# A change to a kernel

A Trainium2 kernel in raw Bass for eight cores. Each change is traced through the code before it is run; then its result is given, and at the end why.

## The inputs

From the reference program:

~~~python
kernel_name = 'mk_adj_preln_d2_adj_r2_28f679'
~~~

The reference program's inputs, by name, type and shape, before any split over the cores:

~~~text
x: float32 [3327, 512]
adj: float32 [3327, 3327]
L0_gnn_weight: float32 [512, 512]
L0_gnn_bias: float32 [512]
L1_gnn_rel_pair_index: int32 [10000, 2]
L1_gnn_Wq: float32 [512, 512]
L1_gnn_bq: float32 [512]
L1_gnn_Wk: float32 [512, 512]
L1_gnn_bk: float32 [512]
~~~

## The kernel

This version passes the check below. Parts that the changes do not touch are left out, as marked.

~~~python
from contextlib import ExitStack
import concourse.bass as bass
import concourse.mybir as mybir
import numpy as np
ALU = mybir.AluOpType
ACT = mybir.ActivationFunctionType
AX = mybir.AxisListType
F32 = mybir.dt.float32
F16 = mybir.dt.float16
BF16 = mybir.dt.bfloat16
I32 = mybir.dt.int32
U32 = mybir.dt.uint32
CORES = 8
P = 128
BANK = 512
N, D = 3327, 512
C = D // P
T = -(-N // P)
NP = T * P
R = -(-N // CORES)
BLOCKS = [(b, min(P, R - b)) for b in range(0, R, P)]
FIRST_ROWS = [min(c * R, N - R) for c in range(CORES)]
HEADS = 8
DK = D // HEADS
PAIRS = 10000
EPS = 1e-5
PARTS = 4
PART_ROWS = P // PARTS
PART_COLS = D // PARTS
assert BLOCKS[-1][1] == PART_ROWS
MASKED = 1e30
SELF_SCORE = 1e-7
GROUP = P
GROUPS = NP // GROUP
H_SCALE = 8.0
ADJ_SCALE = 256.0
G_SCALE = 0.5
W_SCALE = 64.0
def spans(sizes):
    firsts = [sum(sizes[:k]) for k in range(len(sizes))]
    return list(zip(firsts, sizes)), [k for k, n in enumerate(sizes) for _ in range(n)]
LOADS, LOAD_OF = spans([1] * 8 + [2] * 9)
STEPS, STEP_OF = spans([1] * 8 + [2] * 9)
COUNTS = {9: (0, 2), 10: (2, 2), 11: (4, 2), 13: (6, 2), 14: (8, 2)}
LATE_COUNTS = [(10, 9), (19, 2), (21, 5)]
CHUNKS = [*COUNTS.values(), *LATE_COUNTS]
DIRECT = 2
AHEAD = [[], [3], [4], [5], [6], [7], [8], []] + [[s] for s in range(9, len(STEPS))] + [[]]
RING = 8
H_RING = 4
WARM_UP = 16
W_LOAD = 11
W_STEP = 11
W_OPS = 2
assert (len(STEPS) - W_STEP) * W_OPS == 3 * C
assert all(sum(n for _, n in parts) == T for parts in (LOADS, STEPS, CHUNKS))
def gnn_kernel(nc, dram):
    with ExitStack() as ctx:
        own = {
            "x1": ctx.enter_context(nc.sbuf_tensor("x1_own", [P, len(BLOCKS), D], F32)),
            "h2": ctx.enter_context(nc.sbuf_tensor("h2_own", [P, len(BLOCKS), D], F32)),
            "x1_last": ctx.enter_context(nc.sbuf_tensor("x1_last", [P, PART_COLS], F32)),
            "h2_last": ctx.enter_context(nc.sbuf_tensor("h2_last", [P, PART_COLS], F32)),
            "rstd": ctx.enter_context(nc.sbuf_tensor("rstd_own", [P, len(BLOCKS)], F32)),
            "flag": ctx.enter_context(nc.sbuf_tensor("flag", [1, 1], I32)),
        }
        psum = ctx.enter_context(nc.psum_tensor("psum", [P, 8, BANK], F32))
        own["h2_acc"] = [psum[:, bank, :] for bank in (2, 3, C)]
        stored = [ctx.enter_context(nc.semaphore(f"stored{b}")) for b in range(len(BLOCKS))]
        flag_made = ctx.enter_context(nc.semaphore("flag_made"))
        unpacked = ctx.enter_context(nc.semaphore("unpacked"))
        h2_kept = ctx.enter_context(nc.semaphore("h2_kept"))
        engines = (nc.sync, nc.gpsimd, nc.scalar, nc.vector, nc.tensor)
        finish_rows = own_rows(nc, dram, own, psum, stored, flag_made, ctx)
        for engine in engines:
            engine.br("rows_end")
        with nc.body("general_path"):
            for engine in engines:
                for b in range(len(BLOCKS)):
                    engine.wait_ge(stored[b], 16)
            last = len(BLOCKS) - 1
            for b in range(last):
                nc.vector.tensor_scalar(own["h2"][:, b, :], own["h2_acc"][b], own["rstd"][:, b:b + 1], None, ALU.mult)
            ins = nc.vector.tensor_scalar(own["h2_last"][:], own["h2_last"][:], own["rstd"][:, last:], None, ALU.mult)
            ins.then_inc(h2_kept, 1)
            for engine in engines:
                engine.wait_ge(h2_kept, 1)
            for name in ("x1", "h2"):
                for q in range(PARTS):
                    nc.sync.dma_start(own[name][0:PART_ROWS, len(BLOCKS) - 1, q * PART_COLS:(q + 1) * PART_COLS],
                                      own[name + "_last"][q * PART_ROWS:(q + 1) * PART_ROWS, :]).then_inc(unpacked, 16)
            for engine in engines:
                engine.wait_ge(unpacked, 16 * 2 * PARTS)
            with ExitStack() as full:
                h2_all = full.enter_context(nc.sbuf_tensor("h2_all", [P, T, D], F32))
                kT = full.enter_context(nc.sbuf_tensor("kT", [P, C, NP], F32))
# ... lines 97 to 101 left out
        for engine in engines:
            engine.wait_ge(flag_made, 1)
        ones_found = nc.values_load(own["flag"][0:1, 0:1], min_val=0, max_val=2 * P * T * R,
                                     skip_runtime_bounds_check_because="it is a sum over elements of adj")
        for engine in engines:
            engine.br_cond(ones_found > 0, "general_path", "rows_done")
        nc.switch_bb("rows_done")
        for b in range(len(BLOCKS)):
            nc.sync.wait_ge(stored[b], 16)
def own_rows(nc, dram, own, psum, stored, flag_made, ctx):
    with ExitStack() as buffers:
        def sb(name, shape, dt):
            return buffers.enter_context(nc.sbuf_tensor(name, shape, dt))
        def sem(name):
            return ctx.enter_context(nc.semaphore(name))
# ... lines 117 to 125 left out
        w_raw = sb("w_raw", [P, C, D], F32)
        w_hi = sb("w_hi", [P, C, D], F16)
        w_lo = sb("w_lo", [P, C, D], F16)
        bias = sb("bias", [P, D], F32)
        rows_out = sb("rows_out", [P, len(BLOCKS) - 1, D], F32)
        x1_last, h2_last = own["x1_last"], own["h2_last"]
        bias_last = sb("bias_last", [P, PART_COLS], F32)
        rows_last = sb("rows_last", [P, PART_COLS], F32)
        spread_last = sb("spread_last", [P, 6], F32)
        own_part = sb("own_part", [P, PARTS, 6], F32)
        spread_parts = sb("spread_parts", [P, PARTS + 1, 6], F32)
        same_row = sb("same_row", [P, P], F32)
        SETS = T + len(BLOCKS)
        bn6 = sb("bn6", [P, SETS, 2, 6], F32)
        mv = sb("mv", [P, SETS, 2], F32)
        turn = sb("turn", [P, T, 2], F32)
        rstd = sb("rstd", [P, T], F32)
        line = sb("line", [P, T, 2], F32)
        minus_mean = sb("minus_mean", [P, len(BLOCKS)], F32)
        rstd_own = own["rstd"]
        minus_half = sb("minus_half", [P, max(n for _, n in STEPS)], F32)
        zeros = sb("zeros", [P, D], F16)
        sign = sb("sign", [P, max(n for _, n in CHUNKS), R], BF16)
        ones_seen = sb("ones_seen", [P, len(CHUNKS)], F32)
        ones_of_row = sb("ones_of_row", [P, 1], F32)
        ones = sb("ones", [P, 1], F32)
        minus_limit = sb("minus_limit", [P, 1], F32)
        g_acc = [psum[:, c, 0:R] for c in range(C)]
        h32 = [psum[:, C + k, :] for k in range(H_RING)]
        flag_acc = psum[0:1, 0, 0:1]
        h2_acc = own["h2_acc"]
        LAST = len(BLOCKS) - 1
        ROW_ORDER = [0, LAST, *range(1, LAST)]
        PLACE = {b: k for k, b in enumerate(ROW_ORDER)}
        HALF_COLS = [slice(0, D // 2), slice(D // 2, D)]
        HALF_ROWS = [slice(0, R // 2), slice(R // 2, R)]
        last_product = psum[:, C + LAST, 0:PART_COLS]
        spread_acc = psum[:, 1, 0:(PARTS + 1) * 6]
        def part(q):
            return slice(q * PART_ROWS, (q + 1) * PART_ROWS), slice(q * PART_COLS, (q + 1) * PART_COLS)
        def product(b):
            return psum[:, C + b, :]
        x_in = [sem(f"x_in{g}") for g in range(len(LOADS))]
        adj_in = [sem(f"adj_in{g}") for g in range(len(LOADS))]
        w_in = sem("w_in")
        bias_in = sem("bias_in")
        last_in = sem("last_in")
        part_zeroed = sem("part_zeroed")
        own_part_made = sem("own_part_made")
        same_row_made = sem("same_row_made")
        parts_spread = sem("parts_spread")
        parts_joined = sem("parts_joined")
        constants = sem("constants")
        zeros_made = sem("zeros_made")
        spread_done = sem("spread_done")
        var_done = sem("var_done")
        eps_zeroed = sem("eps_zeroed")
        eps_laid = sem("eps_laid")
        scale_laid = sem("scale_laid")
        mean_turned = sem("mean_turned")
# ... lines 186 to 196 left out
        g_lo_made = sem("g_lo_made")
# ... lines 198 to 201 left out
        product_done = sem("product_done")
        link = sem("dve_link")
        h2_made = sem("h2_made")
        rows_made = [sem(f"rows_made{b}") for b in range(len(BLOCKS))]
        act_counted = sem("act_counted")
        act_warm = sem("act_warm")
        last_done = sem("last_done")
        ones_summed = sem("ones_summed")
        ones_total = sem("ones_total")
        def load_first_x(engine, half):
            cols = HALF_COLS[half]
            engine.dma_start(x[:, 0, cols], dram["x_own"][:, 0, cols]).then_inc(x_in[0], 16)
        def load_first_adj(engine, half):
            cols = HALF_ROWS[half]
            engine.dma_start(adjT[:, 0, cols], dram["adjT_own"][:, 0, cols]).then_inc(adj_in[0], 16)
        def load_x(g):
            first, n = LOADS[g]
            nc.sync.dma_start(x[:, first:first + n, :], dram["x_own"][:, first:first + n, :]).then_inc(x_in[g], 16)
        def load_adj(g):
            first, n = LOADS[g]
            nc.sync.dma_start(adjT[:, first:first + n, :], dram["adjT_own"][:, first:first + n, :]
                              ).then_inc(adj_in[g], 16)
        def sync_loads(sp):
            load_first_x(sp, 0)
            load_first_adj(sp, 0)
            load_x(1)
            for g in range(1, len(LOADS)):
                if g + 1 < len(LOADS):
                    load_x(g + 1)
                load_adj(g)
                if g == W_LOAD:
                    sp.dma_start(w_raw[:], dram["w0"]).then_inc(w_in, 16)
            sp.dma_start(bias[:], dram["b0"].rearrange("(a d) -> a d", a=1).broadcast_to([P, D])
                         ).then_inc(bias_in, 16)
            for q in range(PARTS):
                of, cols = part(q)
                sp.dma_start(x1_last[of, :], dram["x_own"][0:PART_ROWS, LAST, cols]).then_inc(last_in, 16)
                sp.dma_start(bias_last[of, :], dram["b0"].rearrange("(a d) -> a d", a=1)[:, cols].broadcast_to(
                    [PART_ROWS, PART_COLS])).then_inc(last_in, 16)
        def sync_stores(sp):
            first, rows = BLOCKS[-1]
            sp.wait_ge(rows_made[LAST], 1)
            sp.dma_start(dram["out"][first:first + rows, :].rearrange("r (q j) -> q r j", q=PARTS), rows_last[:]
                         ).then_inc(stored[LAST], 16)
            for b, (first, rows) in enumerate(BLOCKS[:-1]):
                sp.wait_ge(rows_made[b], 1)
                sp.dma_start(dram["out"][first:first + rows, :], rows_out[0:rows, b, :]).then_inc(stored[b], 16)
        def scales(pool, s):
            t, n = STEPS[s]
            of = slice(t, t + n)
            pool.wait_ge(var_done, s + 1)
            nc.gpsimd.tensor_scalar(turn[:, of, 1], mv[:, of, 0], -H_SCALE, 1.0, ALU.mult, ALU.mult
                                    ).then_inc(mean_turned, 1)
            nc.gpsimd.tensor_tensor(rstd[:, of], mv[:, of, 1], minus_half[:, 0:n], ALU.pow).then_inc(rstd_done, 1)
            pool.wait_ge(mean_turned, s + 1)
            pool.wait_ge(rstd_done, s + 1)
            nc.gpsimd.tensor_tensor(line[:, of, :], turn[:, of, :],
                                    rstd[:, of].rearrange("p (n a) -> p n a", a=1).broadcast_to([P, n, 2]), ALU.mult
                                    ).then_inc(stat_done, 1)
        def row_scales(pool, b):
            pool.wait_ge(var_done, len(STEPS) + PLACE[b] + 1)
            if b < LAST:
                nc.gpsimd.tensor_scalar(minus_mean[:, b:b + 1], mv[:, T + b, 0:1], -1.0, 1.0, ALU.mult, ALU.mult
                                        ).then_inc(mean_turned, 1)
            nc.gpsimd.tensor_tensor(rstd_own[:, b:b + 1], mv[:, T + b, 1:2], minus_half[:, 0:1], ALU.pow
                                    ).then_inc(rstd_done, 1)
        def pool_tiles(pool):
            def split_weight(k, part):
                if part == 0:
                    pool.wait_ge(w_in, 16)
# ... lines 272 to 281 left out
            nc.gpsimd.memset(minus_half[:], -0.5).then_inc(half_made, 1)
            nc.gpsimd.memset(same_row[:], 0.0).then_inc(same_row_made, 1)
            for k, d in enumerate(range(1 - PARTS, PARTS)):
                pool.wait_ge(same_row_made, k + 1)
# ... lines 286 to 297 left out
            for b in range(LAST):
                nc.gpsimd.tensor_tensor(x1[:, b, :], x[:, b, :], bias[:], ALU.add).then_inc(bias_added, 1)
            pool.wait_ge(last_in, 16 * 2 * PARTS)
            nc.gpsimd.tensor_tensor(x1_last[:], x1_last[:], bias_last[:], ALU.add).then_inc(bias_added, 1)
        def pool_rows(pool):
            for b in ROW_ORDER:
                row_scales(pool, b)
        act_counts = [0]
        def count_ones(act, chunk):
            first, n = chunk
            if act_counts[0] > 0:
                act.wait_ge(act_counted, act_counts[0])
            k = CHUNKS.index(chunk)
            nc.scalar.activation(sign[:, 0:n, :], adjT[:, first:first + n, :], ACT.Sign, bias=minus_limit[:],
                                 accum_out=ones_seen[:, k:k + 1]).then_inc(act_counted, 1)
            act_counts[0] += 1
        def act_tiles(act):
            def make_h(t):
                act.wait_ge(stat_done, STEP_OF[t] + 1)
                if t >= H_RING:
                    act.wait_ge(h_lo_made, STEP_OF[t - H_RING] + 1)
                nc.scalar.activation(h32[t % H_RING], x[:, t, :], ACT.Relu, bias=line[:, t, 1:2],
                                     scale=line[:, t, 0:1]).then_inc(h_made, 1)
            def direct_h_high(t):
                act.wait_ge(stat_done, t + 1)
                nc.scalar.activation(h_hi[:, t, :], x[:, t, :], ACT.Relu, bias=line[:, t, 1:2],
                                     scale=line[:, t, 0:1]).then_inc(h_hi_made, 1)
            def ring_free(t, n):
                if t >= RING:
                    act.wait_ge(tile_used, STEP_OF[t + n - 1 - RING] + 1)
            def h_high(s):
                t, n = STEPS[s]
                ring_free(t, n)
                act.wait_ge(h_made, t + n)
                bank, slot = C + t % H_RING, t % RING
                nc.scalar.activation(h_hi[:, slot:slot + n, :], psum[:, bank:bank + n, :], ACT.Copy
                                     ).then_inc(h_hi_made, 1)
            def adj_high(s):
                t, n = STEPS[s]
                ring_free(t, n)
                for g in range(LOAD_OF[t], LOAD_OF[t + n - 1] + 1):
                    act.wait_ge(adj_in[g], 16 if g > 0 else 16 * len(HALF_ROWS))
                slot = t % RING
                nc.scalar.activation(a_hi[:, slot:slot + n, :], adjT[:, t:t + n, :], ACT.Copy,
                                     scale=ADJ_SCALE).then_inc(a_hi_made, 1)
            load_first_x(act, 1)
            load_first_adj(act, 1)
            act.wait_ge(constants, 1)
            nc.scalar.activation(sign[:, 0, 0:1], ones[:], ACT.Copy)
            adj_high(0)
            for t in range(DIRECT):
                direct_h_high(t)
                if t > 0:
                    adj_high(t)
                make_h(t)
            for s, (t, n) in enumerate(STEPS):
                if s >= DIRECT:
                    for k in range(t, t + n):
                        make_h(k)
                    adj_high(s)
                    h_high(s)
                if s in COUNTS:
                    count_ones(act, COUNTS[s])
            count_ones(act, LATE_COUNTS[0])
            for c in range(C):
                act.wait_ge(g_done, c + 1)
                nc.scalar.activation(g_hi[:, c, :], g_acc[c], ACT.Copy,
                                     scale=G_SCALE / (ADJ_SCALE * H_SCALE)).then_inc(g_hi_made, 1)
        def act_rows(act):
            act.wait_ge(act_counted, len(CHUNKS) - 2)
            nc.scalar.activation(sign[:, 0, 0:1], ones[:], ACT.Copy).then_inc(act_warm, 1)
            act.wait_ge(act_warm, 1)
            for b in range(LAST):
                if b + 1 < LAST:
                    count_ones(act, LATE_COUNTS[b + 1])
                act.wait_ge(mean_turned, len(STEPS) + b + 1)
                nc.scalar.activation(h2_acc[b], x1[:, b, :], ACT.Relu, bias=minus_mean[:, b:b + 1]).then_inc(h2_made, 1)
        def dve_tiles(dve):
            def x_spread(t):
                dve.wait_ge(x_in[LOAD_OF[t]], 16 if t > 0 else 16 * len(HALF_COLS))
                nc.vector.bn_stats(bn6[:, t, 0, :], x[:, t, :]).then_inc(spread_done, 1)
            def x_variances(s):
                first, n = STEPS[s]
                dve.wait_ge(spread_done, first + n)
                for k in range(first, first + n):
                    ins = nc.vector.bn_aggr(mv[:, k, :], bn6[:, k].rearrange("p a n -> p (a n)"))
                ins.then_inc(var_done, 1)
            def adj_low(s):
                t, n = STEPS[s]
                slot = t % RING
                dve.wait_ge(a_hi_made, s + 1)
                nc.vector.scalar_tensor_tensor(out=a_lo[:, slot:slot + n, :], in0=adjT[:, t:t + n, :],
                                               scalar=ADJ_SCALE, in1=a_hi[:, slot:slot + n, :], op0=ALU.mult,
                                               op1=ALU.subtract).then_inc(a_lo_made, 1)
            def h_low(s):
                t, n = STEPS[s]
                bank, slot = C + t % H_RING, t % RING
                dve.wait_ge(h_hi_made, s + 1)
                dve.wait_ge(h_made, t + n)
                nc.vector.tensor_tensor(h_lo[:, slot:slot + n, :], psum[:, bank:bank + n, :],
                                        h_hi[:, slot:slot + n, :], ALU.subtract).then_inc(h_lo_made, 1)
            nc.vector.memset(zeros[:], 0.0).then_inc(zeros_made, 1)
            nc.vector.memset(ones[:], 1.0)
            nc.vector.memset(minus_limit[:], 2.0 ** -24 - 1.0).then_inc(constants, 1)
            nc.vector.memset(bn6[:, :, 1, :], 0.0).then_inc(eps_zeroed, 1)
            nc.vector.memset(spread_parts[:, PARTS, :], 0.0).then_inc(eps_zeroed, 1)
            nc.vector.memset(own_part[:], 0.0).then_inc(part_zeroed, 1)
            dve.wait_ge(eps_zeroed, 2)
            nc.vector.memset(bn6[:, :, 1, 2], EPS * D)
            nc.vector.memset(spread_parts[:, PARTS, 2:3], EPS * D / PARTS).then_inc(eps_laid, 1)
            dve.wait_ge(part_zeroed, 1)
            for q in range(PARTS):
                ins = nc.vector.memset(own_part[part(q)[0], q, :], 1.0)
            ins.then_inc(own_part_made, 1)
            x_spread(0)
            dve.wait_ge(eps_laid, 1)
            x_variances(0)
            adj_low(0)
            x_spread(1)
            x_variances(1)
            h_low(0)
            x_spread(2)
            x_variances(2)
            for s in range(1, len(STEPS)):
                low_first = s == 1 or STEPS[s][1] > STEPS[s - 1][1]
                if low_first:
                    adj_low(s)
                for q in AHEAD[s]:
                    for t in range(STEPS[q][0], sum(STEPS[q])):
                        x_spread(t)
                    x_variances(q)
                if not low_first:
                    adj_low(s)
                h_low(s)
        def dve_rows(dve):
            links = [0]
            def linked(ins):
                links[0] += 1
                ins.then_inc(link, 1)
                dve.wait_ge(link, links[0])
            def add_product(b):
                linked(nc.vector.scalar_tensor_tensor(out=x1[:, b, :], in0=product(b), scalar=1.0 / (G_SCALE * W_SCALE),
                                                      in1=x1[:, b, :], op0=ALU.mult, op1=ALU.add))
            def row_variances(b):
                dve.wait_ge(product_done, b + 1)
                add_product(b)
                linked(nc.vector.bn_stats(bn6[:, T + b, 0, :], x1[:, b, :]))
                nc.vector.bn_aggr(mv[:, T + b, :], bn6[:, T + b].rearrange("p a n -> p (a n)")).then_inc(var_done, 1)
            def add_rows(b):
                dve.wait_ge(h2_made, b + 1)
                dve.wait_ge(rstd_done, len(STEPS) + PLACE[b] + 1)
                nc.vector.scalar_tensor_tensor(out=rows_out[:, b, :], in0=h2_acc[b], scalar=rstd_own[:, b:b + 1],
                                               in1=x1[:, b, :], op0=ALU.mult, op1=ALU.add).then_inc(rows_made[b], 1)
            for c in range(C):
                dve.wait_ge(g_hi_made, c + 1)
                nc.vector.scalar_tensor_tensor(out=g_lo[:, c, :], in0=g_acc[c], scalar=G_SCALE / (ADJ_SCALE * H_SCALE),
                                               in1=g_hi[:, c, :], op0=ALU.mult,
                                               op1=ALU.subtract).then_inc(g_lo_made, 1)
            dve.wait_ge(bias_added, len(BLOCKS))
            dve.wait_ge(last_done, 1)
            linked(nc.vector.scalar_tensor_tensor(out=x1_last[:], in0=last_product, scalar=1.0 / (G_SCALE * W_SCALE),
                                                  in1=x1_last[:], op0=ALU.mult, op1=ALU.add))
            linked(nc.vector.bn_stats(spread_last[:], x1_last[:]))
            dve.wait_ge(own_part_made, 1)
            nc.vector.tensor_tensor(spread_parts[:, 0:PARTS, :],
                                    spread_last[:].rearrange("p (a n) -> p a n", a=1).broadcast_to([P, PARTS, 6]),
                                    own_part[:], ALU.mult).then_inc(parts_spread, 1)
            row_variances(0)
            dve.wait_ge(parts_joined, 1)
            nc.vector.bn_aggr(mv[:, T + LAST, :], spread_acc).then_inc(var_done, 1)
            dve.wait_ge(var_done, len(STEPS) + PLACE[LAST] + 1)
            linked(nc.vector.tensor_scalar(h2_last[:], x1_last[:], mv[:, T + LAST, 0:1], 0.0, ALU.subtract, ALU.max))
            row_variances(1)
            dve.wait_ge(rstd_done, len(STEPS) + PLACE[LAST] + 1)
            nc.vector.scalar_tensor_tensor(out=rows_last[:], in0=h2_last[:], scalar=rstd_own[:, LAST:], in1=x1_last[:],
                                           op0=ALU.mult, op1=ALU.add).then_inc(rows_made[LAST], 1)
            row_variances(2)
            dve.wait_ge(act_counted, len(CHUNKS))
            nc.vector.tensor_reduce(ones_of_row[:], ones_seen[:], AX.X, ALU.add).then_inc(ones_summed, 1)
            for b in range(LAST):
                add_rows(b)
            dve.wait_ge(ones_total, 1)
            nc.vector.tensor_scalar(flag[0:1, 0:1], flag_acc, float(P * T * R), None, ALU.add).then_inc(flag_made, 1)
        def pe_products(pe):
            def times_high(t, c, a):
                nc.tensor.matmul(g_acc[c], h_hi[:, t % RING, c * P:(c + 1) * P], a[:, t % RING, :],
                                 start=(t == 0 and a is a_hi), stop=False)
            def times_low(t, c):
                return nc.tensor.matmul(g_acc[c], h_lo[:, t % RING, c * P:(c + 1) * P], a_hi[:, t % RING, :],
                                        start=False, stop=(t == T - 1))
# ... lines 488 to 512 left out
            def high_times_weight(b):
                first, rows = BLOCKS[b]
                for k in range(C):
                    if b == 0:
                        pe.wait_ge(g_hi_made, k + 1)
                    hi = g_hi[:, k, first:first + rows]
                    nc.tensor.matmul(product(b), hi, w_hi[:, k, :], start=(k == 0), stop=False)
                    nc.tensor.matmul(product(b), hi, w_lo[:, k, :], start=False, stop=False)
            def low_times_weight(b):
                first, rows = BLOCKS[b]
                for k in range(C):
                    mm = nc.tensor.matmul(product(b), g_lo[:, k, first:first + rows], w_hi[:, k, :], start=False,
                                          stop=(k == C - 1))
                mm.then_inc(product_done, 1)
            high_times_weight(0)
            first, rows = BLOCKS[LAST]
            for k in range(C):
                pe.wait_ge(g_lo_made, k + 1)
                for g, w in ((g_hi, w_hi), (g_hi, w_lo), (g_lo, w_hi)):
                    for q in range(PARTS):
                        of, cols = part(q)
                        mm = nc.tensor.matmul(last_product[of, :], g[:, k, first:first + rows], w[:, k, cols],
                                              start=(k == 0 and w is w_hi and g is g_hi),
                                              stop=(k == C - 1 and g is g_lo))
            mm.then_inc(last_done, 1)
            low_times_weight(0)
            high_times_weight(1)
            pe.wait_ge(same_row_made, 2 * PARTS)
            pe.wait_ge(parts_spread, 1)
            nc.tensor.matmul(spread_acc, same_row[:], spread_parts[:].rearrange("p q n -> p (q n)"), start=True, stop=True
                             ).then_inc(parts_joined, 1)
            low_times_weight(1)
            high_times_weight(2)
            low_times_weight(2)
            pe.wait_ge(constants, 1)
            pe.wait_ge(ones_summed, 1)
            nc.tensor.matmul(flag_acc, ones_of_row[:], ones[:], start=True, stop=True).then_inc(ones_total, 1)
        sync_loads(nc.sync)
        pool_tiles(nc.gpsimd)
        act_tiles(nc.scalar)
        dve_tiles(nc.vector)
        pe_products(nc.tensor)
        def finish_rows():
            sync_stores(nc.sync)
            pool_rows(nc.gpsimd)
            act_rows(nc.scalar)
            dve_rows(nc.vector)
        return finish_rows
def all_keys(nc, dram, psum, h2_all, kT):
    HALF = T // 2
    assert T % 2 == 0
    with ExitStack() as ctx:
        def sb(name, shape, dt):
            return ctx.enter_context(nc.sbuf_tensor(name, shape, dt))
        def sem(name):
            return ctx.enter_context(nc.semaphore(name))
# ... lines 569 to 576 left out
        row = sb("all_row", [P, D], F32)
        h2T = sb("all_h2T", [P, C, P], F32)
        bn6 = sb("all_bn6", [P, 6], F32)
        mv = sb("all_mv", [P, 2], F32)
# ... lines 581 to 588 left out
        x_in = sem("all_x_in")
# ... lines 590 to 595 left out
        var_done = sem("all_var_done")
# ... lines 597 to 611 left out
        def _(sp):
            sp.dma_start(h[:], dram["x_all"]).then_inc(x_in, 16)
            sp.dma_start(w0[:], dram["w0"]).then_inc(inputs_in, 16)
            sp.dma_start(wkT[:], dram["wkT"]).then_inc(inputs_in, 16)
            sp.dma_start(bk[:], dram["bk"]).then_inc(inputs_in, 16)
            sp.dma_start(bias[:], dram["b0"].rearrange("(a d) -> a d", a=1).broadcast_to([P, D])).then_inc(inputs_in, 16)
            for j in range(GROUPS):
                for half in range(2):
                    if j + half > 0:
                        sp.wait_ge(half_used, 2 * j + half)
                    sp.dma_start(adjT[:], dram["adjT_all"][j, :, half * HALF:(half + 1) * HALF, :]).then_inc(half_in, 16)
                for t in range(j * GROUP // P, (j + 1) * GROUP // P):
                    if t > 0:
# ... lines 625 to 627 left out
        def _(pool):
# ... lines 629 to 633 left out
            steps = [0]
            def step(ins):
                steps[0] += 1
                ins.then_inc(pool_step, 1)
                pool.wait_ge(pool_step, steps[0])
            pool.wait_ge(ident_made, 1)
            for s in range(2 * T):
                pool.wait_ge(var_done, s + 1)
                nc.gpsimd.tensor_scalar(minus_mean[:], mv[:, 0:1], -1.0, 1.0, ALU.mult, ALU.mult)
                step(nc.gpsimd.tensor_scalar(var_eps[:], mv[:, 1:2], EPS, 1.0, ALU.add, ALU.mult))
# ... lines 644 to 648 left out
                step(nc.gpsimd.tensor_tensor(rstd[:], var_eps[:], minus_half[:], ALU.pow))
                nc.gpsimd.tensor_tensor(nmr[:], minus_mean[:], rstd[:], ALU.mult).then_inc(stat_done, 1)
        @block.scalar
        def _(act):
            for t in range(T):
                act.wait_ge(stat_done, t + 1)
                nc.scalar.activation(h[:, t, :], h[:, t, :], ACT.Relu, bias=nmr[:], scale=rstd[:]).then_inc(h_made, 1)
            for j in range(GROUPS):
                act.wait_ge(half_used, 2 * (j + 1))
                if j > 0:
                    act.wait_ge(row_done, j * GROUP // P)
                for c in range(C):
                    ins = nc.scalar.activation(gT[:, c, :], g_acc[c], ACT.Copy)
                ins.then_inc(g_kept, 1)
                for t in range(j * GROUP // P, (j + 1) * GROUP // P):
                    act.wait_ge(stat_done, T + t + 1)
                    nc.scalar.activation(h2_all[:, t, :], row[:], ACT.Relu, bias=nmr[:], scale=rstd[:]).then_inc(h2_made, 1)
                    act.wait_ge(h2_turned, t + 1)
                    if t > 0:
                        act.wait_ge(k_done, t)
                    nc.scalar.activation(h2T[:].rearrange("p c n -> p (c n)"), turned, ACT.Copy).then_inc(h2T_kept, 1)
        @block.vector
        def _(dve):
            def spreads(values, s):
                nc.vector.bn_stats(bn6[:], values).then_inc(spread, 1)
                dve.wait_ge(spread, s + 1)
                if s > 0:
                    dve.wait_ge(stat_done, s)
                nc.vector.bn_aggr(mv[:], bn6[:]).then_inc(var_done, 1)
                dve.wait_ge(var_done, s + 1)
            dve.wait_ge(x_in, 16)
            for t in range(T):
                spreads(h[:, t, :], t)
            dve.wait_ge(inputs_in, 16 * 4)
            for t in range(T):
# ... lines 684 to 691 left out
                for c in range(C):
                    ins = nc.vector.tensor_scalar(kT[:, c, t * P:(t + 1) * P], k_acc[:, c * P:(c + 1) * P],
                                                  bk[:, c:c + 1], None, ALU.add)
                ins.then_inc(k_kept, 1)
        @block.tensor
        def _(pe):
# ... lines 698 to 700 left out
            for j in range(GROUPS):
                if j > 0:
                    pe.wait_ge(g_kept, j)
                for half in range(2):
                    pe.wait_ge(half_in, 16 * (2 * j + half + 1))
                    for c in range(C):
                        for n in range(HALF):
# ... lines 708 to 734 left out
def attention(nc, dram, own, psum, h2_all, kT, stored):
    ENTRY_ROWS = max(r for r in range(1, P + 1) if PAIRS % r == 0)
    ENTRY_COLS = PAIRS // ENTRY_ROWS
    COLS = [(c, min(BANK, NP - c)) for c in range(0, NP, BANK)]
    BATCHES = [(j, min(BANK // P, T - j)) for j in range(0, T, BANK // P)]
    assert R * N + PAIRS < 1 << 24
    with ExitStack() as ctx:
        def sb(name, shape, dt):
            return ctx.enter_context(nc.sbuf_tensor(name, shape, dt))
        def sem(name):
            return ctx.enter_context(nc.semaphore(name))
# ... lines 746 to 765 left out
        listed_dram = nc.dram_tensor("listed_pairs", [R * N + PAIRS, 1], F32).ap()
        listed_rows = listed_dram[0:R * N, :].rearrange("(r c) a -> r (c a)", c=N)
        turned, q_acc, out_acc = psum[:, 0, :], psum[:, 1, :], psum[:, 4, :]
        def dots(head, k):
            return psum[:, 2 + (head * len(COLS) + k) % 2, :]
# ... lines 771 to 797 left out
        def _(sp):
# ... lines 799 to 807 left out
            for b, (first, rows) in enumerate(BLOCKS):
# ... lines 809 to 812 left out
                sp.wait_ge(result_made, b + 1)
                sp.wait_ge(stored[b], 16)
                sp.dma_start(dram["out"][first:first + rows, :], result[0:rows, :]).then_inc(result_stored, 16)
            sp.wait_ge(result_stored, 16 * len(BLOCKS))
        @block.gpsimd
        def _(pool):
            nc.gpsimd.iota(column[:], pattern=[[1, NP]], base=0, channel_multiplier=0,
                           allow_small_or_imprecise_dtypes=True)
            nc.gpsimd.iota(spare[:], pattern=[[1, ENTRY_COLS]], base=R * N, channel_multiplier=ENTRY_COLS,
                           allow_small_or_imprecise_dtypes=True).then_inc(iota_made, 1)
            nc.gpsimd.memset(found[:], 1.0)
            nc.gpsimd.memset(ident[:], 0.0).then_inc(ident_step, 1)
# ... lines 825 to 836 left out
        @block.scalar
        def _(act):
            for b, (first, rows) in enumerate(BLOCKS):
                for head in range(HEADS):
                    act.wait_ge(top_made, b * HEADS + head + 1)
                    nc.scalar.activation(score[0:rows, :], score[0:rows, :], ACT.Exp, bias=minus_top[0:rows], scale=1.0,
                                         accum_out=total[0:rows]).then_inc(exp_done, 1)
        @block.vector
        def _(dve):
            links = [0]
            def linked(ins):
                links[0] += 1
                ins.then_inc(link, 1)
                dve.wait_ge(link, links[0])
            last = BLOCKS[-1][1]
# ... lines 852 to 871 left out
            for b, (first, rows) in enumerate(BLOCKS):
# ... lines 873 to 881 left out
                for c in range(C):
                    ins = nc.vector.tensor_scalar(qT[:, c, of], q_acc[:, c * P:c * P + rows], bq[:, c:c + 1], None, ALU.add)
                ins.then_inc(q_kept, 1)
                dve.wait_ge(masks_in, 32 * (b + 1))
                bias_b, scale_b, score_b, mean_b = (wide[of, :] for wide in (bias_of, scale_of, score, factor))
# ... lines 887 to 895 left out
                for head in range(HEADS):
                    heads_before = b * HEADS + head
                    for k, (col, n) in enumerate(COLS):
                        dve.wait_ge(dots_done, heads_before * len(COLS) + k + 1)
                        nc.vector.tensor_tensor(score[of, col:col + n], dots(head, k)[of, 0:n], scale_of[of, col:col + n],
                                                ALU.mult).then_inc(dots_used, 1)
                    dve.wait_ge(dots_used, (heads_before + 1) * len(COLS))
                    linked(nc.vector.tensor_tensor(score_b, score_b, bias_b, ALU.add))
                    linked(nc.vector.tensor_reduce(top[of], score_b, AX.X, ALU.max))
                    nc.vector.tensor_scalar(minus_top[of], top[of], -1.0, None, ALU.mult).then_inc(top_made, 1)
                    dve.wait_ge(exp_done, heads_before + 1)
                    linked(nc.vector.reciprocal(share[of], total[of]))
# ... lines 908 to 912 left out
                    else:
                        ins = nc.vector.scalar_tensor_tensor(out=mean_b, in0=score_b, scalar=share[of], in1=mean_b,
                                                             op0=ALU.mult, op1=ALU.add)
                    ins.then_inc(factor_made, 1)
                    dve.wait_ge(factor_made, heads_before + 1)
                for g, (j, n) in enumerate(BATCHES):
# ... lines 919 to 923 left out
                if b > 0:
                    dve.wait_ge(result_stored, 16 * b)
                nc.vector.tensor_tensor(result[of, :], out_acc[of, :], x1[of, b, :], ALU.add).then_inc(result_made, 1)
        @block.tensor
        def _(pe):
# ... lines 929 to 931 left out
            for b, (first, rows) in enumerate(BLOCKS):
# ... lines 933 to 947 left out
                for head in range(HEADS):
                    c, lanes = head * DK // P, slice(head * DK % P, head * DK % P + DK)
                    for k, (col, n) in enumerate(COLS):
# ... lines 951 to 953 left out
                        nc.tensor.matmul(dots(head, k)[0:rows, 0:n], qT[lanes, c, 0:rows], kT[lanes, c, col:col + n],
                                         start=True, stop=True).then_inc(dots_done, 1)
                pe.wait_ge(factor_made, (b + 1) * HEADS)
                for g, (j, n) in enumerate(BATCHES):
# ... lines 958 to 970 left out
def build_program():
    nc = bass.Bass("TRN2", target_bir_lowering=False)
    shapes = {
        "x_own": ([P, T, D], F32), "adjT_own": ([P, T, R], F32), "w0": ([P, C, D], F32), "b0": ([D], F32),
        "x_all": ([P, T, D], F32), "adjT_all": ([GROUPS, P, T, GROUP], F32), "adj_own": ([R, N], F32),
        "own_nodes": ([P, len(BLOCKS) + 1], I32), "pairs": ([PAIRS, 2], I32), "wqT": ([P, C, D], F32),
        "bq": ([P, C], F32), "wkT": ([P, C, D], F32), "bk": ([P, C], F32),
    }
    dram = {n: nc.dram_tensor(n, s, dt, kind="ExternalInput").ap() for n, (s, dt) in shapes.items()}
    dram["out"] = nc.dram_tensor("out", [R, D], F32, kind="ExternalOutput").ap()
    gnn_kernel(nc, dram)
    return nc
def by_partition(a):
    return np.ascontiguousarray(a.reshape(-1, P, a.shape[1]).transpose(1, 0, 2))
# ... lines 985 to 1000 left out
    for first in FIRST_ROWS:
# ... lines 1002 to 1011 left out
~~~

## The check

Each version is built for the chip and then run in the instruction-level simulator with its race detector on. The run must end, and the outputs must be finite and agree with the reference within bounds. A version can fail by a data race, a semaphore race, a deadlock, NaN or inf, wrong values, a read of memory that it has not written, or a refusal by the build. The simulator fills memory that was never written with NaN and refuses most reads of bytes that still belong to an earlier tile.

## Change 1, to the kernel above

~~~diff
--- before.py
+++ after.py
@@ -42,10 +42,11 @@
 LOADS, LOAD_OF = spans([1] * 8 + [2] * 9)
 STEPS, STEP_OF = spans([1] * 8 + [2] * 9)
 COUNTS = {9: (0, 2), 10: (2, 2), 11: (4, 2), 13: (6, 2), 14: (8, 2)}
-LATE_COUNTS = [(10, 9), (19, 2), (21, 5)]
+LATE_COUNTS = [(10, 9), (19, 7)]
 CHUNKS = [*COUNTS.values(), *LATE_COUNTS]
 DIRECT = 2
 AHEAD = [[], [3], [4], [5], [6], [7], [8], []] + [[s] for s in range(9, len(STEPS))] + [[]]
+HALVED = 2
 RING = 8
 H_RING = 4
 WARM_UP = 16
@@ -132,8 +133,7 @@
         bias_last = sb("bias_last", [P, PART_COLS], F32)
         rows_last = sb("rows_last", [P, PART_COLS], F32)
         spread_last = sb("spread_last", [P, 6], F32)
-        own_part = sb("own_part", [P, PARTS, 6], F32)
-        spread_parts = sb("spread_parts", [P, PARTS + 1, 6], F32)
+        eps_part = sb("eps_part", [P, 6], F32)
         same_row = sb("same_row", [P, P], F32)
         SETS = T + len(BLOCKS)
         bn6 = sb("bn6", [P, SETS, 2, 6], F32)
@@ -160,7 +160,7 @@
         HALF_COLS = [slice(0, D // 2), slice(D // 2, D)]
         HALF_ROWS = [slice(0, R // 2), slice(R // 2, R)]
         last_product = psum[:, C + LAST, 0:PART_COLS]
-        spread_acc = psum[:, 1, 0:(PARTS + 1) * 6]
+        spread_acc = psum[:, 1, 0:(PARTS + 1) * 6].rearrange("p (q n) -> p q n", n=6)
         def part(q):
             return slice(q * PART_ROWS, (q + 1) * PART_ROWS), slice(q * PART_COLS, (q + 1) * PART_COLS)
         def product(b):
@@ -170,8 +170,6 @@
         w_in = sem("w_in")
         bias_in = sem("bias_in")
         last_in = sem("last_in")
-        part_zeroed = sem("part_zeroed")
-        own_part_made = sem("own_part_made")
         same_row_made = sem("same_row_made")
         parts_spread = sem("parts_spread")
         parts_joined = sem("parts_joined")
@@ -208,9 +206,9 @@
         last_done = sem("last_done")
         ones_summed = sem("ones_summed")
         ones_total = sem("ones_total")
-        def load_first_x(engine, half):
+        def load_first_x(engine, t, half):
             cols = HALF_COLS[half]
-            engine.dma_start(x[:, 0, cols], dram["x_own"][:, 0, cols]).then_inc(x_in[0], 16)
+            engine.dma_start(x[:, t, cols], dram["x_own"][:, t, cols]).then_inc(x_in[t], 16)
         def load_first_adj(engine, half):
             cols = HALF_ROWS[half]
             engine.dma_start(adjT[:, 0, cols], dram["adjT_own"][:, 0, cols]).then_inc(adj_in[0], 16)
@@ -222,9 +220,9 @@
             nc.sync.dma_start(adjT[:, first:first + n, :], dram["adjT_own"][:, first:first + n, :]
                               ).then_inc(adj_in[g], 16)
         def sync_loads(sp):
-            load_first_x(sp, 0)
+            for t in range(HALVED):
+                load_first_x(sp, t, 0)
             load_first_adj(sp, 0)
-            load_x(1)
             for g in range(1, len(LOADS)):
                 if g + 1 < len(LOADS):
                     load_x(g + 1)
@@ -238,14 +236,17 @@
                 sp.dma_start(x1_last[of, :], dram["x_own"][0:PART_ROWS, LAST, cols]).then_inc(last_in, 16)
                 sp.dma_start(bias_last[of, :], dram["b0"].rearrange("(a d) -> a d", a=1)[:, cols].broadcast_to(
                     [PART_ROWS, PART_COLS])).then_inc(last_in, 16)
+        def store_block(engine, b):
+            first, rows = BLOCKS[b]
+            engine.wait_ge(rows_made[b], 1)
+            engine.dma_start(dram["out"][first:first + rows, :], rows_out[0:rows, b, :]).then_inc(stored[b], 16)
         def sync_stores(sp):
             first, rows = BLOCKS[-1]
             sp.wait_ge(rows_made[LAST], 1)
             sp.dma_start(dram["out"][first:first + rows, :].rearrange("r (q j) -> q r j", q=PARTS), rows_last[:]
                          ).then_inc(stored[LAST], 16)
-            for b, (first, rows) in enumerate(BLOCKS[:-1]):
-                sp.wait_ge(rows_made[b], 1)
-                sp.dma_start(dram["out"][first:first + rows, :], rows_out[0:rows, b, :]).then_inc(stored[b], 16)
+            for b in range(LAST - 1):
+                store_block(sp, b)
         def scales(pool, s):
             t, n = STEPS[s]
             of = slice(t, t + n)
@@ -340,7 +341,8 @@
                 slot = t % RING
                 nc.scalar.activation(a_hi[:, slot:slot + n, :], adjT[:, t:t + n, :], ACT.Copy,
                                      scale=ADJ_SCALE).then_inc(a_hi_made, 1)
-            load_first_x(act, 1)
+            for t in range(HALVED):
+                load_first_x(act, t, 1)
             load_first_adj(act, 1)
             act.wait_ge(constants, 1)
             nc.scalar.activation(sign[:, 0, 0:1], ones[:], ACT.Copy)
@@ -364,17 +366,18 @@
                 nc.scalar.activation(g_hi[:, c, :], g_acc[c], ACT.Copy,
                                      scale=G_SCALE / (ADJ_SCALE * H_SCALE)).then_inc(g_hi_made, 1)
         def act_rows(act):
-            act.wait_ge(act_counted, len(CHUNKS) - 2)
+            act.wait_ge(act_counted, len(CHUNKS) - 1)
             nc.scalar.activation(sign[:, 0, 0:1], ones[:], ACT.Copy).then_inc(act_warm, 1)
             act.wait_ge(act_warm, 1)
             for b in range(LAST):
-                if b + 1 < LAST:
-                    count_ones(act, LATE_COUNTS[b + 1])
                 act.wait_ge(mean_turned, len(STEPS) + b + 1)
                 nc.scalar.activation(h2_acc[b], x1[:, b, :], ACT.Relu, bias=minus_mean[:, b:b + 1]).then_inc(h2_made, 1)
+                if b == 0:
+                    count_ones(act, LATE_COUNTS[1])
+            store_block(act, LAST - 1)
         def dve_tiles(dve):
             def x_spread(t):
-                dve.wait_ge(x_in[LOAD_OF[t]], 16 if t > 0 else 16 * len(HALF_COLS))
+                dve.wait_ge(x_in[LOAD_OF[t]], 16 if t >= HALVED else 16 * len(HALF_COLS))
                 nc.vector.bn_stats(bn6[:, t, 0, :], x[:, t, :]).then_inc(spread_done, 1)
             def x_variances(s):
                 first, n = STEPS[s]
@@ -400,15 +403,10 @@
             nc.vector.memset(ones[:], 1.0)
             nc.vector.memset(minus_limit[:], 2.0 ** -24 - 1.0).then_inc(constants, 1)
             nc.vector.memset(bn6[:, :, 1, :], 0.0).then_inc(eps_zeroed, 1)
-            nc.vector.memset(spread_parts[:, PARTS, :], 0.0).then_inc(eps_zeroed, 1)
-            nc.vector.memset(own_part[:], 0.0).then_inc(part_zeroed, 1)
+            nc.vector.memset(eps_part[:], 0.0).then_inc(eps_zeroed, 1)
             dve.wait_ge(eps_zeroed, 2)
             nc.vector.memset(bn6[:, :, 1, 2], EPS * D)
-            nc.vector.memset(spread_parts[:, PARTS, 2:3], EPS * D / PARTS).then_inc(eps_laid, 1)
-            dve.wait_ge(part_zeroed, 1)
-            for q in range(PARTS):
-                ins = nc.vector.memset(own_part[part(q)[0], q, :], 1.0)
-            ins.then_inc(own_part_made, 1)
+            nc.vector.memset(eps_part[:, 2:3], EPS * D / PARTS).then_inc(eps_laid, 1)
             x_spread(0)
             dve.wait_ge(eps_laid, 1)
             x_variances(0)
@@ -454,17 +452,13 @@
                                                in1=g_hi[:, c, :], op0=ALU.mult,
                                                op1=ALU.subtract).then_inc(g_lo_made, 1)
             dve.wait_ge(bias_added, len(BLOCKS))
+            row_variances(0)
             dve.wait_ge(last_done, 1)
             linked(nc.vector.scalar_tensor_tensor(out=x1_last[:], in0=last_product, scalar=1.0 / (G_SCALE * W_SCALE),
                                                   in1=x1_last[:], op0=ALU.mult, op1=ALU.add))
-            linked(nc.vector.bn_stats(spread_last[:], x1_last[:]))
-            dve.wait_ge(own_part_made, 1)
-            nc.vector.tensor_tensor(spread_parts[:, 0:PARTS, :],
-                                    spread_last[:].rearrange("p (a n) -> p a n", a=1).broadcast_to([P, PARTS, 6]),
-                                    own_part[:], ALU.mult).then_inc(parts_spread, 1)
-            row_variances(0)
+            nc.vector.bn_stats(spread_last[:], x1_last[:]).then_inc(parts_spread, 1)
             dve.wait_ge(parts_joined, 1)
-            nc.vector.bn_aggr(mv[:, T + LAST, :], spread_acc).then_inc(var_done, 1)
+            nc.vector.bn_aggr(mv[:, T + LAST, :], spread_acc.rearrange("p q n -> p (q n)")).then_inc(var_done, 1)
             dve.wait_ge(var_done, len(STEPS) + PLACE[LAST] + 1)
             linked(nc.vector.tensor_scalar(h2_last[:], x1_last[:], mv[:, T + LAST, 0:1], 0.0, ALU.subtract, ALU.max))
             row_variances(1)
@@ -521,13 +515,15 @@
             def low_times_weight(b):
                 first, rows = BLOCKS[b]
                 for k in range(C):
+                    if b == 0:
+                        pe.wait_ge(g_lo_made, k + 1)
                     mm = nc.tensor.matmul(product(b), g_lo[:, k, first:first + rows], w_hi[:, k, :], start=False,
                                           stop=(k == C - 1))
                 mm.then_inc(product_done, 1)
             high_times_weight(0)
+            low_times_weight(0)
             first, rows = BLOCKS[LAST]
             for k in range(C):
-                pe.wait_ge(g_lo_made, k + 1)
                 for g, w in ((g_hi, w_hi), (g_hi, w_lo), (g_lo, w_hi)):
                     for q in range(PARTS):
                         of, cols = part(q)
@@ -535,11 +531,14 @@
                                               start=(k == 0 and w is w_hi and g is g_hi),
                                               stop=(k == C - 1 and g is g_lo))
             mm.then_inc(last_done, 1)
-            low_times_weight(0)
             high_times_weight(1)
             pe.wait_ge(same_row_made, 2 * PARTS)
             pe.wait_ge(parts_spread, 1)
-            nc.tensor.matmul(spread_acc, same_row[:], spread_parts[:].rearrange("p q n -> p (q n)"), start=True, stop=True
+            pe.wait_ge(eps_laid, 1)
+            for q in range(PARTS):
+                of = part(q)[0]
+                nc.tensor.matmul(spread_acc[:, q, :], same_row[of, :], spread_last[of, :], start=True, stop=True)
+            nc.tensor.matmul(spread_acc[:, PARTS, :], same_row[:], eps_part[:], start=True, stop=True
                              ).then_inc(parts_joined, 1)
             low_times_weight(1)
             high_times_weight(2)
~~~

### Trace

1. The hunks, in order.
 - `LATE_COUNTS` becomes `[(10, 9), (19, 7)]`; `HALVED = 2` is new.
 - `own_part` and `spread_parts` go; `eps_part [P, 6]` is new.
 - `spread_acc` (PSUM bank 1, 30 columns) becomes a `[P, 5, 6]` view.
 - Semaphores `part_zeroed` and `own_part_made` go.
 - `load_first_x` takes a tile; x tiles 0 and 1 load in halves from SP and ACT.
 - `store_block` is new; block 2 is stored from ACT.
 - `act_rows` has a new expression for its warm threshold, still 6, and one late count after block 0.
 - `x_spread` waits for 32 on tiles 0 and 1.
 - DVE constants: `eps_part` is laid in place of the masks.
 - `dve_rows`: `row_variances(0)` moves ahead of the last block; `bn_stats` now raises `parts_spread`.
 - PE: `low_times_weight(0)` moves forward with the `g_lo_made` waits; the spread matmul becomes four 32-row matmuls and one full one.

2. Counts. T = 26, R = 416, BLOCKS = 128, 128, 128, 32, LAST = 3. CHUNKS sums to 10 + 9 + 7 = 26, so the assert holds, and `len(CHUNKS)` is 7. `act_tiles` makes five counts and `LATE_COUNTS[0]`, six in all. The warm-up waits for `act_counted >= 6`, which is met. At b == 0, `count_ones` waits for 6 and raises it to 7; DVE waits for 7. `sign` holds 9 tiles, and 7 are written after `act.wait_ge(act_warm, 1)`. `ones_seen` column 6 is written before the reduce. `adj_high` has already waited for all adj loads. This closes.

3. Halved loads. For t = 1, SP issues `x[:, 1, 0:256]` and ACT issues `x[:, 1, 256:512]`, each adding 16 to `x_in[1]`. `load_x(1)` is gone, and g = 1 starts with `load_x(2)`, so the total is 32. Can a partial count satisfy the reader? `16 if t >= HALVED else 16 * len(HALF_COLS)` demands 32, the full sum. `LOAD_OF[1]` is 1. ACT's own reads come behind `stat_done`, which follows `spread_done` and the variance. This closes on the threshold of 32.

4. `eps_part`. The zeroing memset raises `eps_zeroed` to 2 with the `bn6` memset; DVE waits for 2, then writes column 2 and raises `eps_laid` to 1. PE has `pe.wait_ge(eps_laid, 1)`, and `x_variances(0)` still has its own wait. The `bn6` EPS memset comes before the memset that raises `eps_laid` on the same strict FIFO, so that wait covers it too. No printed line reads a removed buffer or semaphore.

5. PE order. `high_times_weight(0)` fills bank 4. `low_times_weight(0)` waits for `g_lo_made` 1 to 4 and raises `product_done` to 1. The last block then reads `g_lo` with no wait of its own; PE has already passed the threshold of 4. Its output is bank 7, at four column tiles with K = 128. DVE does `row_variances(0)` on bank 4 while PE writes bank 7, then reads bank 7 after `last_done` while PE writes bank 5. No bank is shared there. Is there a cycle? PE waits for `parts_spread`, which needs `product_done` 1 and `last_done` 1, both issued before. DVE then waits for `parts_joined`, which PE issues before `low_times_weight(1)`. There is no cycle.

6. Semaphore values on DVE: block 0 raises `var_done` to 18 and LAST to 19, matching PLACE 0 and 1. Pool's `mean_turned` goes 18, 19, 20 for blocks 0, 1, 2, and ACT waits for `17 + b + 1`. `bn_stats(spread_last)` is no longer linked, but its only reader is PE, behind `parts_spread`. `x1_last` was linked before that read.

7. ACT writes `h2_acc[0]` in bank 2 after `mean_turned` 18, which follows DVE's reads of `g_acc[2]`. Bank 4 is reused as `h2_acc[2]` after `mean_turned` 20, long after DVE consumed `product(0)`. This closes.

8. Store from ACT. `store_block(act, 2)` waits for `rows_made[2]`. DVE needs `h2_made` 3 and `act_counted` 7, both issued by ACT before the store. `stored[2]` still gets 16, and SP stores blocks 0 and 1. The stored DRAM rows are disjoint. This closes.

9. Values of the spread. The old operand was masked to zero outside part q, so its K = 128 product equals a product over the 32 rows of part q. The eps set sums four rows of EPS·D/4. The columns are disjoint, and every start=True group is a single matmul, so clearing the bank's bits loses nothing. The 30 columns merge back into one run for `bn_aggr`. The arithmetic agrees.

10. Legality. `same_row[of, :]` and `spread_last[of, :]` start at partitions 0, 32, 64 and 96, with both operands aligned. The Trainium skill's tensor-engine page gives these as valid row tile positions. Output is 128 partitions by 6 fp32, within one bank. Space falls: 96 + 120 bytes leave and 24 arrive per partition.

11. Are the four matmuls ordered against one another in PSUM? q = 0 uses row tile 0, q = 1 row tile 32, then 64 and 96. Each writes all four quadrants of bank 1: columns 0:6, 6:12, 12:18, 18:24. The loop `for q in range(PARTS)` has no increment or wait between trips, and only the fifth matmul raises `parts_joined`. The Trainium skill's "PSUM — Partial Sum Buffer" says different row tiles may not access one bank at the same time, that software must synchronise them, and that disjoint addresses in one bank × quadrant still collide. It reports error 1004 at four or more fp32 columns; here there are six. The tensor-engine page has matmuls on distinct row groups running concurrently, starting about 4 ns apart.

12. Does in-order completion close this? Start and end in program order do not prevent overlap, which that page's row-tiling figures rely on. The old form was one K = 128 matmul, with no second row tile. The last-block matmuls differ by column tile over disjoint partitions, which is allowed. So nothing printed closes step 11.

13. Weighing. Counts, waits, values and space hold. The standing fault is four unsynchronised writes from different row tiles into bank 1, present on every schedule. The remaining doubt is whether the simulator's race detector models TensorE against itself by row tile; if it does not, the values come out right and the version passes. The forecast is a PSUM bank conflict at the spread matmuls.

Verdict before the run: it fails with a data race (chance of passing: 40 in 100).

### Result

The version failed with a data race.

~~~text
PsumBankConflict: PSUM bank conflict (core 0): PE WRITE(psum) and the earlier PE WRITE(psum) both use PSUM bank 1, partitions 0-31, and nothing orders them: the earlier instruction is PE instruction #397 and engine PE is only synchronized with PE instructions through #388. PSUM collision: two Tensor Engine matmuls from different row tiles (stationary operands at SBUF partitions 0 and 32, tiling mode 32x128) write the same PSUM bank quadrant (partitions 0-127 and 0-127) without ordering. The PE array runs different row tiles of one tiling mode concurrently; on trn2 this is NRT error 1004 (PSUM_COLLISION) at 4 or more fp32 columns per matmul and silently wrong sums at 1-2 columns.
Prior Instruction I-1102 :  PE Matmult out=[dt.float32@psum_set+512:[[4096, 128], [1, 6]]] in=[dt.float32@spread_last_set:[[6, 32], [1, 6]], dt.float32@same_row_set:[[128, 32], [1, 128]]] start_tensor_calc=True stop_tensor_calc=True tile_size=(32, 128) tile_position=(0, 0) 
Current Instruction I-1103 :  PE Matmult out=[dt.float32@psum_set+518:[[4096, 128], [1, 6]]] in=[dt.float32@spread_last_set+192:[[6, 32], [1, 6]], dt.float32@same_row_set+4096:[[128, 32], [1, 128]]] start_tensor_calc=True stop_tensor_calc=True tile_size=(32, 128) tile_position=(32, 0) 
~~~

## Trying a fix

Step 11 found this. I-1102 and I-1103 are the q = 0 and q = 1 spread matmuls, at tile positions (0, 0) and (32, 0), writing psum+512 and +518 in bank 1; PE is synchronized only through #388, short of #397. Each trip needs a completion wait.

~~~diff
--- before.py
+++ after.py
@@ -458,5 +458,5 @@
                                                   in1=x1_last[:], op0=ALU.mult, op1=ALU.add))
             nc.vector.bn_stats(spread_last[:], x1_last[:]).then_inc(parts_spread, 1)
-            dve.wait_ge(parts_joined, 1)
+            dve.wait_ge(parts_joined, PARTS + 1)
             nc.vector.bn_aggr(mv[:, T + LAST, :], spread_acc.rearrange("p q n -> p (q n)")).then_inc(var_done, 1)
             dve.wait_ge(var_done, len(STEPS) + PLACE[LAST] + 1)
@@ -538,5 +538,7 @@
             for q in range(PARTS):
                 of = part(q)[0]
-                nc.tensor.matmul(spread_acc[:, q, :], same_row[of, :], spread_last[of, :], start=True, stop=True)
+                nc.tensor.matmul(spread_acc[:, q, :], same_row[of, :], spread_last[of, :], start=True, stop=True
+                                 ).then_inc(parts_joined, 1)
+                pe.wait_ge(parts_joined, q + 1)
             nc.tensor.matmul(spread_acc[:, PARTS, :], same_row[:], eps_part[:], start=True, stop=True
                              ).then_inc(parts_joined, 1)
~~~

PE waits for parts_joined 1, 2, 3 and 4 after the four row-tile matmuls, so the next write to bank 1, including the eps matmul, starts after the last completed. The fifth raises it to 5, the count DVE now demands. Every awaited increment is issued before its wait, so no cycle arises. Each group is one start=True matmul on its own columns. The remaining risk is a fault in the reordered rows that the first one hid. Chance of passing: 90 in 100.

The patched version passed the check.

The run confirms that the ordered row-tile matmuls, with DVE waiting for five counts, pass the check; the patched version was not run on a chip. The patch cures the fault and keeps the split and `eps_part`. It gives up the overlap of the spread matmuls. "Each trip needs a completion wait" is tested only as a whole: no run shows that the wait after q = 3, before the full-height matmul, is needed.

## Why change 1 failed

The rule stands in the result's message and in the Trainium skill's PSUM page: different row tiles of one tiling mode may not write one bank and quadrant at once, and software must order them. Neither disjoint columns nor queue order is enough.

Before the change, the masked `spread_parts` let one matmul with K = 128 write all the columns, so no second row tile wrote the bank. A chip would be harmed as well. This kernel on a chip: not run.

The trace in hindsight. The forecast was right. Step 11 decided it, and step 12 rightly refused to let in-order completion close it.

The result settles the doubt of step 13: the race detector does model TensorE against itself by row tile. The 40 percent left for a pass rested on that guess about the checker, not on the code.

Step 9's "sums four rows of EPS·D/4" rests on how `same_row` is filled, which is partly left out; the patched version relies on the same fill. The moved block-0 work, halved loads, merged late count and ACT store also stand in the patched version.

To carry over. When one full-height matmul is split into matmuls over partition slices of the operands, check whether the pieces become different row tiles that write the same PSUM bank and quadrants; disjoint columns and queue order do not make that safe.
